# A change to a kernel

A Trainium2 kernel in Tile. Each change is traced through the code before it is run; then its result is given, and at the end why.

## The inputs

From the reference program:

~~~python
kernel_name = 'mk_conv_seq_d2_conv_nchw512_f4ee38'
~~~

The reference program's inputs, by name, type and shape:

~~~text
x: float32 [8, 512, 32, 32]
L0_conv_gn_weight: float32 [512]
L0_conv_gn_bias: float32 [512]
L0_conv_w_qkv: float32 [1536, 512]
L0_conv_b_qkv: float32 [1536]
L0_conv_w_proj: float32 [512, 512]
L0_conv_b_proj: float32 [512]
L1_conv_gamma: float32 [512]
L1_conv_beta: float32 [512]
L1_conv_q_w: float32 [512, 512]
L1_conv_q_b: float32 [512]
L1_conv_k_w: float32 [512, 512]
L1_conv_k_b: float32 [512]
L1_conv_v_w: float32 [512, 512]
L1_conv_v_b: float32 [512]
L1_conv_p_w: float32 [512, 512]
L1_conv_p_b: float32 [512]
~~~

## The kernel

This version passes the check below. Parts that the changes do not touch are left out, as marked.

~~~python
from contextlib import ExitStack
import concourse.bass as bass
import concourse.tile as tile
from concourse import mybir
from concourse.bass import ds, ts
from concourse.masks import make_identity
from concourse._compat import with_exitstack
F32 = mybir.dt.float32
I32 = mybir.dt.int32
AF = mybir.ActivationFunctionType
ALU = mybir.AluOpType
AX = mybir.AxisListType
# ... lines 13 to 19 stand in the diff
def two_attention_blocks_kernel(
    ctx: ExitStack,
    tc: tile.TileContext,
    x: bass.AP,
# ... lines 24 to 27 left out
):
    nc = tc.nc
    B, C, T = x.shape
    KC = C // P
    HT = T // 2
    NS = T // P
    const = ctx.enter_context(tc.tile_pool(name="const", bufs=1))
    small = ctx.enter_context(tc.tile_pool(name="small", bufs=3))
# ... lines 36 to 43 left out
    def matmul(*args, **kw):
        tc.keep_in_program_order(nc.tensor.matmul(*args, **kw))
    def transpose(*args):
        tc.keep_in_program_order(nc.tensor.transpose(*args))
# ... lines 48 to 54 left out
    dram = ctx.enter_context(tc.tile_pool(name="dram", bufs=1, space=bass.MemoryType.DRAM))
    products = {n: dram.tile([C, C], F32, name=f"product_{n}") for n in "mz"}
    weights = {"q": w[0], "k": w[1], "v": w[2], "p": w[3], **products}
    class GroupNorm:
        def __init__(self, layer, uid, pinned=False, halves=False):
# ... lines 60 to 62 left out
        def half_stats(self, c, half, xh):
            if self.st[c] is None:
                self.st[c] = small.tile([P, 2, 6], F32, tag="bnst", bufs=8, name=f"bnst_{self.uid}_{c}")
            stats = nc.vector.bn_stats(self.st[c][:, half, :], xh)
# ... lines 67 to 70 left out
        def stats(self, c, xt):
# ... lines 72 to 88 left out
        def affine(self, ps):
            self.over_group(ps, self.dv)
            ve = small.tile([P, KC], F32, tag="ve", name=f"ve_{self.uid}")
            nc.vector.tensor_scalar(ve, ps, EPS, None, ALU.add)
            rstd = small.tile([P, KC], F32, tag="rstd", name=f"rstd_{self.uid}")
            nc.gpsimd.tensor_tensor(rstd, ve, mhalf, ALU.pow)
            self.s = small.tile([P, KC], F32, tag="s", bufs=4, name=f"s_{self.uid}")
# ... lines 96 to 98 left out
            self.b = small.tile([P, KC], F32, tag="b", bufs=4, name=f"b_{self.uid}")
            nc.gpsimd.tensor_tensor(self.b, pcols(f"gn_b{self.layer}"), ms, ALU.subtract)
        def apply(self, engine, dst, src, c):
            s, b = self.s[:, c : c + 1], self.b[:, c : c + 1]
            if engine is nc.scalar:
                tc.keep_in_program_order(nc.scalar.activation(dst, src, AF.Identity, bias=b, scale=s))
            else:
                engine.tensor_scalar(dst, src, s, b, ALU.mult, ALU.add)
    def left_sums(lo, hi, s124, add, sub):
        n = len(lo)
        s1, s2, s4 = ([f(j) for j in range(n)] for f in s124)
        a11, a21, a12, a22 = [l[0] for l in lo], [l[1] for l in lo], [h[0] for h in hi], [h[1] for h in hi]
        steps = [lambda j=j: add(s1[j], a21[j], a22[j]) for j in range(n)]
        steps += [lambda j=j: sub(s2[j], s1[j], a11[j]) for j in range(n)]
        steps += [lambda j=j: sub(a21[j], a11[j], a21[j]) for j in range(n)]
        steps += [lambda j=j: sub(s4[j], a12[j], s2[j]) for j in range(n)]
        return {1: a11, 2: a12, 3: s4, 4: a22, 5: s1, 6: s2, 7: a21}, steps
    def right_sums(lo, hi, t124, sub):
        n = len(lo)
        t1, t2, t4 = ([f(j) for j in range(n)] for f in t124)
        b11, b12, b21, b22 = [l[0] for l in lo], [l[1] for l in lo], [h[0] for h in hi], [h[1] for h in hi]
        steps = [lambda j=j: sub(t1[j], b12[j], b11[j]) for j in range(n)]
        steps += [lambda j=j: sub(t2[j], b22[j], t1[j]) for j in range(n)]
        steps += [lambda j=j: sub(b12[j], b22[j], b12[j]) for j in range(n)]
        steps += [lambda j=j: sub(t4[j], b21[j], t2[j]) for j in range(n)]
# ... lines 124 to 129 stand in the diff
        rowpool = ctx.enter_context(tc.tile_pool(name="rows", bufs=3, space=bass.MemoryType.DRAM))
        stretches = B * (2 * KC + 1)
        all_rows = dram.tile([stretches, 2, 4, P], F32, name="all_rows")
        taken = []
        apool = ctx.enter_context(tc.tile_pool(name="kept", bufs=2, space=bass.MemoryType.DRAM))
        spool = ctx.enter_context(tc.tile_pool(name="spill", bufs=2, space=bass.MemoryType.DRAM))
        ps_acc = ctx.enter_context(tc.tile_pool(name="ps_acc", bufs=2, space=bass.MemoryType.PSUM))
        def big_tile(name, shape=(P, T)):
            return big.tile(list(shape), F32, tag="big", name=name)
        def pair_tile(name):
            return big_tile(name, (P, 2, HT))
        def acc_tile(name):
            return ps_acc.tile([P, HT], F32, tag="acc", name=name)
        ps_pools = []
        ps_stack = ctx.enter_context(ExitStack())
        def psum_pools(stage, bufs):
            finish()
            ps_stack.close()
            ps_pools[:] = [
                ps_stack.enter_context(
                    tc.tile_pool(name=f"ps_{stage}_{n}", bufs=bufs, space=bass.MemoryType.PSUM)
                ) for n in "abc"
            ]
        def load_x(b, c, what):
            t = big_tile(f"{what}_{b}_{c}")
            nc.sync.dma_start(t, x[b, c * P : (c + 1) * P, :])
            return t
        background = []
        def run_background(n):
            for _ in range(min(n, len(background))):
                background.pop(0)()
        tail = []
        def finish():
            while tail:
                tail.pop(0)()
        def wino(uid, mm, done, middle=(6, 2, 5, 7), hooks=(), after=(), back=2):
            hooks = list(hooks)
            ps, t1, u2, u3 = {}, {}, {}, {}
            bank = {1: "a", 2: "a", 6: "b", 7: "b", 4: "b", 5: "c", 3: "c"}
            def u_tile(what, i):
                return upool.tile([P, HT], F32, tag=f"{what}{i}", bufs=2 if what == "t" else 1, name=f"{what}{i}_{uid}")
# ... lines 171 to 173 left out
            def step(p):
                n = bank[p]
                for i in range(2):
                    start = (n, i) not in ps
                    if start:
                        ps[n, i] = ps_pools["abc".index(n)].tile([P, HT], F32, tag="ps", name=f"ps{n}{i}_{uid}")
                    mm(p, i, ps[n, i], start)
                    if p == 1:
                        t1[i] = u_tile("t", i)
                        nc.scalar.copy(t1[i], ps["a", i])
                    elif p == 2:
                        done(i, 0, 0, ps["a", i], None)
                    elif p == 6:
                        upper(u2, i, "u")
                    elif p == 7:
                        upper(u3, i, "w")
                        done(i, 1, 1, ps["c", i], u3[i])
                    elif p == 4:
                        done(i, 1, 0, ps["b", i], t1[i])
                    elif p == 3:
                        done(i, 0, 1, ps["c", i], u2[i])
                run_background(back)
                for f in hooks.pop(0) if hooks else ():
# ... lines 197 to 201 left out
            tail.extend([lambda: step(4), lambda: step(3), *after])
        wdram = {n: dram.tile([P, 7, 2, C // 2], F32, name=f"sums_{n}") for n in weights}
        def weight_factors(t):
            return {p: t[:, ORDER.index(p), :, :] for p in range(1, 8)}
        def prepare(n):
# ... lines 207 to 209 left out
            for p, kh, mh in ((1, 0, 0), (7, 0, 1), (4, 1, 1), (2, 1, 0)):
                load = nc.sync.dma_start(f[p], half(kh, mh))
                if n == "v":
                    tc.keep_in_program_order(load)
            _, steps = left_sums(
                [(f[1], f[7])], [(f[2], f[4])], (lambda j: f[5], lambda j: f[6], lambda j: f[3]),
                lambda *a: tc.keep_in_program_order(nc.vector.tensor_add(*a)),
                lambda *a: tc.keep_in_program_order(nc.vector.tensor_sub(*a)),
# ... lines 218 to 224 stand in the diff
                u = wpool.tile([P, 4, 7, P], F32, tag="w", name=f"prepare2_{n}")
                u = [u[:, i, :, :] for i in range(4)]
            else:
                u = [big_tile(f"prepare2_{n}_{i}", (P, 7, P)) for i in range(4)]
# ... lines 229 to 231 left out
            for dst, x, y, op in (
                (s1, a21, a22, ALU.add), (s2, s1, a11, ALU.subtract), (s3, a11, a21, ALU.subtract),
                (s4, a12, s2, ALU.subtract),
            ):
                tc.keep_in_program_order(engine.tensor_tensor(dst, x, y, op))
            for j, f in enumerate((a11, a12, s4, a22, s1, s2, s3)):
# ... lines 238 to 246 left out
        def load_weight(pin=lambda ins: ins):
            if uses:
                n = uses.pop(0)
                t = wpool.tile([P, 7 * C], F32, tag="w", name=f"w_{n[0]}_{len(uses)}")
                if isinstance(n, tuple):
# ... lines 252 to 254 left out
                    pin(nc.sync.dma_start(t, wdram2[n[0]][:, 4 * i : 4 + 3 * i]))
                else:
                    t = t.rearrange("p (i k m) -> p i k m", i=7, k=2)
                    pin(nc.sync.dma_start(t, wdram[n]))
                loaded.append((n, t))
        def weight_part(n):
            name, t = loaded.pop(0)
            assert name == n
# ... lines 263 to 270 stand in the diff
                [lambda j, t=t: t[:, j, :] for t in tiles], sub,
            )
        def by_channel(wf, hf, uid, done, **kw):
            def mm(p, i, ps, start):
                for k in range(2):
                    matmul(ps, wf[p][:, k, ts(i, P)], hf[p][k], start=start and k == 0, stop=k == 1, skip_group_check=True)
            wino(uid, mm, done, **kw)
        def by_token(wf, hf, name, **kw):
            out = [big_tile(f"{name}_{j}", (P, 2, C)) for j in range(NS // 2)]
            def mm(p, i, ps, start):
                for jj in range(2):
                    for k in range(2):
                        matmul(
                            ps[:, ts(jj, C // 2)], hf[p][k][:, ts(2 * i + jj, P)], wf[p][:, k, :],
                            start=start and (jj, k) == (0, 0), stop=(jj, k) == (1, 1), skip_group_check=True,
                        )
            def done(i, r, c, ps, u):
                dst = out[2 * c + i][:, :, ts(r, C // 2)]
                src = ps.rearrange("p (a b) -> p a b", a=2)
                if u is None:
                    nc.scalar.copy(dst, src)
                else:
                    nc.vector.tensor_add(dst, src, u.rearrange("p (a b) -> p a b", a=2))
            wino(name, mm, done, **kw)
            return out
        def biased(out, bias):
            def done(i, r, c, ps, u):
                oc = 2 * r + i
                dst = out[oc][:, ts(c, HT)]
                if u is None:
                    nc.scalar.activation(dst, ps, AF.Identity, bias=bias[:, oc : oc + 1])
                else:
                    nc.vector.scalar_tensor_tensor(dst, ps, bias[:, oc : oc + 1], u, ALU.add, ALU.add)
            return done
        def channel_tiles(name):
            return [big_tile(f"{name}_{c}") for c in range(KC)]
        def conv(wf, hf, bias, name, **kw):
# ... lines 308 to 317 stand in the diff
                def make(engine=engine, ops=((t1, b12, b11), (t2, b22, t1), (t3, b22, b12), (t4, b21, t2))):
                    for dst, x, y in ops:
                        pin(engine.tensor_tensor(dst, x, y, ALU.subtract))
                steps.append(make)
            return f, steps
        def query_factors(f, uid):
            t = big_tile(f"inner_{uid}", (P, 4, 2 * P))
            s1, s2, s3, s4 = (t[:, i, :] for i in range(4))
            a11, a21, a12, a22 = (f[k][:, ts(i, 2 * P)] for k in range(2) for i in range(2))
            for dst, x, y, op in (
                (s1, a21, a22, ALU.add), (s2, s1, a11, ALU.subtract), (s3, a11, a21, ALU.subtract),
                (s4, a12, s2, ALU.subtract),
            ):
                tc.keep_in_program_order(nc.gpsimd.tensor_tensor(dst, x, y, op))
            return {1: a11, 2: a12, 3: s4, 4: a22, 5: s1, 6: s2, 7: s3}
        def inner_steps(uid, parity, k, mm, add, y, x, extra, after7, final, early=()):
# ... lines 334 to 339 left out
            def put(dst, n, at):
                if x is None:
                    (d,) = dst
                    nc.scalar.copy(d, ps[n])
                else:
                    add(dst, ps[n], x(*at))
            def step(j):
                if j == 1:
# ... lines 348 to 350 left out
                    nc.scalar.copy(ps["b"], ps["a"])
                elif j == 6:
                    mm(ps["b"], 6, False)
                    put([keep_tmp("u2", "u")], "b", (0, 1))
                    extra(0, 1, True, False)
                elif j == 2:
# ... lines 357 to 387 left out
        def conv2(n, f, bias, name, hooks=(), after=(), by_tokens=False):
# ... lines 389 to 397 left out
            def add(dst, ps, x):
# ... lines 399 to 408 left out
            def more(dst, x, y, r, cc):
                (d,), (x,), (y,) = (blocks([at], r, cc) for at in (dst, x, y))
                nc.gpsimd.tensor_tensor(d, x, y, ALU.add)
            def biased_half(i, c):
                if bias is not None:
                    for r in range(2):
                        oc = 2 * i + r
                        t = out[oc][:, ts(c, HT)]
                        tc.keep_in_program_order(nc.scalar.activation(t, t, AF.Identity, bias=bias[:, oc : oc + 1]))
            def pair(s, products, y, x, final):
                def written(r, cc):
                    to = blocks(y, r, cc)
                    if s < 3 or bias is None:
# ... lines 422 to 424 left out
                def mm(ps, j, start):
                    for i, p in enumerate(products):
                        wt = w[:, i, j - 1, :]
                        if not by_tokens:
                            matmul(ps[:, i, :], wt, f[p][j], start=start and i == 0, stop=True, skip_group_check=True)
                            continue
                        for h in range(2):
                            matmul(
                                ps[:, i, ts(h, P)], f[p][j][:, ts(h, P)], wt,
                                start=start and (i, h) == (0, 0), stop=True, skip_group_check=True,
                            )
                def extra(r, cc, read, done):
                    if products == (7,):
                        if read:
                            more((0, 1), (0, 1), (1, 1), r, cc)
                        if done:
                            more((1, 1), (1, 0), (1, 1), r, cc)
                inner_steps(
                    f"{name}_{s}", s % 2, len(products), mm, add, written, x and (lambda *at: blocks(x, *at)),
                    extra, hooks.pop(0) if hooks else (), final,
                )
            weights2 = [weight_part((n, 0))]
            pair(0, (1, 5), [(1, 0), (1, 1)], None, [])
            pair(1, (2, 6), [(0, 0), (0, 1)], [(1, 0), (1, 0)], [load_weight, lambda: biased_half(0, 0)])
            weights2.append(weight_part((n, 1)))
# ... lines 450 to 456 stand in the diff
                for i in range(4):
                    matmul(
                        sums[ts(i, 32), t, :, :], ones, totals[t][:, :, ts(i, P)],
                        start=t == 0, stop=t == n - 1, skip_group_check=True,
                    )
            rows = all_rows[len(taken) : len(taken) + n]
            taken.extend(totals)
            line = rpool.tile([P, 2, 2, P], F32, tag="line", bufs=1, name=f"line_{uid}")[:, :n]
            queue = direct or nc.sync
            lines = lambda d: d.rearrange("t j i n -> i (t j) n"), line[0:P:32].rearrange("p t a b -> p (t a) b")
            if direct:
# ... lines 468 to 474 stand in the diff
                flat = lambda t: t.rearrange("t j i n -> (t j i n)").rearrange("(p m) -> p m", p=P)
                queue.dma_start(cols, flat(raw_rows))
                recs = small.tile([P, 16], F32, tag="recs", name=f"recs_{uid}")[:, : n * 8]
                nc.vector.reciprocal(recs, cols)
                queue.dma_start(flat(rows), recs)
            if across:
                r = pair_tile(f"r_{uid}")
                for j in range(2):
                    row = rows[0, j : j + 1].rearrange("j i n -> j (i n)")
                    queue.dma_start(r[:, j, :], row.to_broadcast([P, HT]))
            else:
                r = rpool.tile([P, 2, HT], F32, tag="r", bufs=1, name=f"r_{uid}")[:, :n]
                for j in range(2):
                    row = rows[:, j : j + 1].rearrange("t o i n -> o t (i n)")
                    queue.dma_start(r[ts(j, 64)], row.to_broadcast([64, n, HT]))
            return r
# ... lines 491 to 502 stand in the diff
                            matmul(
# ... lines 504 to 518 stand in the diff
                            matmul(
                                av[ts(j, 64), :], v(s, 2 * hp + j),
# ... lines 521 to 530 stand in the diff
                    nc.scalar.copy(dst, av)
                    totals.append(total)
                    if hp < KC - 1 or store:
                        if tb == 0:
                            continue
                        dst = a[hp].rearrange("p (t n) -> p t n", t=2)
# ... lines 537 to 561 stand in the diff
            def blocks(at, r, cc):
                return [e[at[1], cc, at[0]][:, :, ts(r, 2 * P)]]
            def add(dst, ps, x):
                nc.vector.tensor_add(dst[0], ps, x[0])
            def more(dst, x, y, r, cc):
# ... lines 567 to 582 stand in the diff
                    for i in range(2):
                        matmul(
                            ps[:, i, :], f[p][j][:, ts(i, P)], g2[p][j], start=start and i == 0, stop=True, skip_group_check=True
                        )
                def extra(r, cc, read, written):
                    if p == 6 and written:
                        more((0, 1), (1, 0), (1, 1), r, cc)
                    if p == 7 and written:
                        more((1, 1), (1, 0), (1, 1), r, cc)
                inner_steps(
                    f"{uid}_{s}", s % 2, 2, mm, add, lambda *at: blocks(y, *at), x and (lambda *at: blocks(x, *at)),
# ... lines 594 to 614 stand in the diff
            def mm(p, i, ps, start):
                for k in range(4):
                    matmul(
                        ps, zf[p][k // 2][:, k % 2, ts(i, P)], ef[p][k], start=start and k == 0, stop=k == 3, skip_group_check=True
                    )
            def done(i, row, c, ps, u):
                oc = 2 * row + i
                o = acc_tile(f"o_{uid}_{oc}_{c}") if (row, c) == (1, 1) else ps
                if u is not None:
                    nc.vector.tensor_add(o, ps, u)
                nc.vector.tensor_mul(o, o, r[:, c, :])
                xh = xt[oc][:, ts(c, HT)]
# ... lines 627 to 634 stand in the diff
        def ps_tile(n, name):
            return acc_tile(name) if n == "acc" else ps_pools["abc".index(n)].tile([P, HT], F32, tag="ps", name=name)
        def spread(f, n):
# ... lines 638 to 645 stand in the diff
                for o in range(KC):
                    transpose(pt[o][:, ts(kc, P)], wt[kc][:, ts(o, P)], ident[0])
            spread(lambda o, copy: tc.keep_in_program_order(copy(t[o], pt[o])), KC)
            return t
        def product(lhs, rhs, nm, hooks=(), bank="a"):
            hooks = dict(hooks)
            ts_ = [pair_tile(f"prod{nm}_{h}") for h in range(2)]
            for ic in range(KC):
                ps = ps_tile(bank, f"ps_w{nm}_{ic}")
                for kc in range(KC):
                    matmul(ps, lhs[kc][:, ts(ic, P)], rhs[kc], start=(kc == 0), stop=(kc == KC - 1))
                    if ic * KC + kc in hooks:
                        hooks[ic * KC + kc]()
                nc.scalar.copy(ts_[ic // 2][:, ic % 2, :], ps)
                if ic % 2:
                    nc.sync.dma_start(
                        products[nm][ts(ic // 2, C // 2), :].rearrange("(kc p) o -> p kc o", p=P), ts_[ic // 2]
                    )
        def bias_products(lhs):
            n = len(lhs)
            ps = acc_tile("ps_bias")
            for kc in range(KC):
                for i, (m, vec) in enumerate(lhs):
                    matmul(ps[32 * i : 32 * i + 1, :], pcol(vec, kc), m[kc], start=(kc == 0), stop=(kc == KC - 1))
            row = big_tile("bias_rows")
            rows = dram.tile([n, C], F32, name="bias_rows_dram")
            for i in range(n):
                nc.vector.tensor_copy(row[32 * i : 32 * i + 1, :C], ps[32 * i : 32 * i + 1, :])
            nc.sync.dma_start(rows, row[0 : 32 * n : 32, :C])
            cols = const.tile([P, n, KC], F32, name="bias_cols")
            for i in range(n):
# ... lines 677 to 690 stand in the diff
            hf, steps = image_factors(h0, "h0_0")
            def normed():
                norm.affine(acc_tile("gvar_0_0")[:, :KC])
                for c in range(KC):
                    norm.apply(nc.scalar if c % 2 else nc.gpsimd, h0[c], h0[c], c)
# ... lines 696 to 703 stand in the diff
            for n in "qk":
                background.extend(first[n][1])
            v = by_token(weight_factors(first["v"][0]), hf, "v0_0", middle=(2, 5, 6, 7), back=4)
            finish()
            run_background(len(background))
# ... lines 709 to 711 left out
            background.extend(lambda c=c: norm1.stats(c, x1[c]) for c in range(len(x1)))
            q = conv(weight_factors(first["q"][0]), hf, pcols("bq0"), "q0_0")
            keep2("q", first["q"][0])
            keep2("k", first["k"][0])
            t, steps = prepare("m")
            k = conv(weight_factors(first["k"][0]), hf, pcols("bk0"), "k0_0", hooks=[[], [], [], [], steps])
            finish()
# ... lines 719 to 725 stand in the diff
            keep2("p", p0)
            keep("p", p0)
            bias = bias_products([(wk, "bq1"), (raw_p, "bv1"), (raw_p0, "bv0")])
            product(wv, raw_p, "z", bank="b")
            norm1.affine(acc_tile("gvar_0_1")[:, :KC])
# ... lines 731 to 738 stand in the diff
                ],
            }
            return lambda s, head: v[s // 2][:, s % 2, ts(head, 64)], q, k, norm1, later
# ... lines 742 to 744 left out
        def load_again(b, c, what):
            t = big_tile(f"{what}_{b}_{c}")
            nc.sync.dma_start(t, spills[b][c])
            return t
        def all_background():
            run_background(len(background))
        def begun(load, norm, b, what):
            t = [None] * KC
            def start(c):
                t[c] = load(b, c, what)
# ... lines 755 to 758 left out
        def factors_ahead(h, loads, applies, uid):
            made, hooks = {}, [[] for _ in range(5)]
            def begin():
                for f in loads:
                    f()
                hf, t = image_factors(h, uid)
                made["inner"], inner = inner_factors(hf, uid)
                hooks[1] += applies[:1]
                hooks[2] += [applies[1], inner[0], *t[:2]]
                hooks[3] += [*applies[2:], inner[1], *t[2:4]]
                hooks[4] += [*inner[2:4], lambda: background.extend([*t[4:6], *inner[4:6], *t[6:], inner[6]])]
            hooks[0].append(begin)
            return hooks, made
        def projection(b, af, xt, hooks=()):
            norm = GroupNorm(1, f"1_{b}", pinned=b > 0)
            stats, rest = [], []
            def residual(i, r, c, ps, u):
                oc = 2 * r + i
                xh = xt[oc][:, ts(c, HT)]
                tc.keep_in_program_order(
# ... lines 779 to 790 left out
            def store():
# ... lines 792 to 794 left out
            by_channel(
                weight("p"), af, f"p_{b}", residual, middle=(5, 6, 7, 2), hooks=[[], [], hooks, [], [add_rest]],
                after=[load_weight, store],
            )
            return norm, stats
        def projection2(b, inner, hooks):
# ... lines 801 to 805 left out
            def store():
# ... lines 807 to 809 left out
            stats = [lambda c=c: norm.stats(c, xt[c]) for c in range(KC)]
# ... lines 811 to 844 left out
        def layer1_scores(b, inner, hooks=()):
# ... lines 846 to 848 left out
            gf, gsteps = left_sums(
                [halves(t) for t in g[:2]], [halves(t) for t in g[2:]], [lambda j, t=t: t[:, j, :] for t in stiles],
                lambda *a: tc.keep_in_program_order(nc.vector.tensor_add(*a)),
                lambda *a: tc.keep_in_program_order(nc.vector.tensor_sub(*a)),
            )
            return gf, gsteps
        def layer1_rest(b, inner, gf, gsteps, stats, hooks, ahead):
            first = query_factors(gf[1], f"1_1_{b}")
            total, ef = scores1(inner, gf, gsteps, first, f"1_{b}", stats)
            state = {}
            def sums():
                state["r"] = reciprocals([total], f"1_{b}", True, nc.sync)
            z = by_token(
                weight("z"), hf, f"z1_{b}", hooks=[*hooks, [sums]], back=3,
                after=[load_weight, lambda: background.extend(zsteps)],
# ... lines 864 to 866 left out
            stiles = [big_tile(f"sz{i}_{b}", (P, 2, 2, C // 2)) for i in (1, 2, 4)]
# ... lines 868 to 873 left out
        here = lambda *t: tc.keep_in_program_order(nc.vector.tensor_sub(*t))
        x1, plan = None, {}
        for b in range(B):
            extra = [[] for _ in range(2 * 2 * KC)]
            for i, fs in later.items():
                extra[i] += fs
            later = {}
            last = b + 1 == B
            if b > 0:
                h, uid = x1, f"h1_{b - 1}"
            else:
                h, loads, applies = begun(load_x, norm0, 1, "h0")
                uid = "h0_1"
                for f in loads:
                    f()
                plan = {2 * c + 3: [f] for c, f in enumerate(applies)}
# ... lines 890 to 905 stand in the diff
            psum_pools(f"attention_{b}", 1)
            if last:
                scaled, _ = attention0(b, q, k, v, a, extra)
                for f in steps[4:7]:
# ... lines 910 to 912 left out
                for f in ih:
                    f()
                norm1, stats = projection(b, af, xt, [*scaled, steps[7]])
                gf, gsteps = layer1_scores(b - 1, inner)
                _, _, mean, affine = norm_hooks(norm1, f"1_{b}")
                h, loads, applies = begun(load_again, norm1, b, "h1")
                ahead = [loads, *([f] for f in applies)]
                layer1_rest(b - 1, inner, gf, gsteps, stats, [[], mean, [], affine], ahead)
# ... lines 921 to 928 stand in the diff
                gf, gsteps = layer1_scores(b - 1, inner)
                h, loads, applies = begun(load_x, norm0, b + 1, "h0")
                ahead, made = factors_ahead(h, loads, applies, f"h0_{b + 1}")
                ahead[0][:0], ahead[3][:0] = scaled[:1], scaled[1:]
                layer1_rest(b - 1, inner, gf, gsteps, [], [[]] * 4, ahead)
                v, norm0 = values(b + 1, made["inner"])
                inner = made["inner"]
            else:
# ... lines 937 to 948 stand in the diff
                q_hooks[0] += [ia[1], *t[2:4], ia[2]]
                q_hooks[1] += [ia[3], *t[4:6]]
                q_hooks[3] += [ia[4]]
                p_hooks[0] += [*t[6:], ia[5], ia[6]]
            q_hooks, p_hooks = ([[] for _ in range(4)] for _ in range(2))
            q, k = keys_and_queries(
                b + 1, inner, norm0, [lambda c=c: load_a(c) for c in range(KC)], [factors_of_a], q_hooks
            )
            x1, plan = projection2(b, inner_a, p_hooks)
        hf, steps = image_factors(h, f"h1_{B - 1}")
        inner, sums2 = inner_factors(hf, f"h1_{B - 1}")
        for f in steps + sums2:
            f()
        gf, gsteps = layer1_scores(B - 1, inner)
        layer1_rest(B - 1, inner, gf, gsteps, [], [[]] * 4, ())
        finish()
        assert len(taken) == stretches
        every = big_tile("every_row", (P, stretches * 8))
        nc.sync.dma_start(every, all_rows.rearrange("s j i n -> (s j i n)").rearrange("(p m) -> p m", p=P))
        good = small.tile([P, 2], F32, tag="good", name="good")
        for i, (op, limit, within) in enumerate(
            ((ALU.min, RECIPROCALS_MIN, ALU.is_ge), (ALU.add, RECIPROCALS_MAX, ALU.is_le))
        ):
            extreme = small.tile([P, 1], F32, tag="extreme", name=f"extreme{i}")
            nc.vector.tensor_reduce(extreme, every, AX.X, op)
# ... lines 974 to 978 left out
        nc.vector.tensor_scalar(flag, ps[0:1, 0:1], -1.0, float(P), ALU.mult, ALU.add)
    def general_path(b, ctx):
        imgs = ctx.enter_context(tc.tile_pool(name="gimg", bufs=1))
        qkpool = ctx.enter_context(tc.tile_pool(name="gqka", bufs=1))
        work = ctx.enter_context(tc.tile_pool(name="gwork", bufs=2))
        ps_sc = ctx.enter_context(tc.tile_pool(name="gps_sc", bufs=2, space=bass.MemoryType.PSUM))
        ps_acc = ctx.enter_context(tc.tile_pool(name="gps_acc", bufs=2, space=bass.MemoryType.PSUM))
        wpool = ctx.enter_context(tc.tile_pool(name="gw", bufs=2))
        ident = qkpool.tile([P, P], F32, tag="ident", name="g_ident")
        make_identity(nc, ident)
# ... lines 989 to 993 left out
            return ps_acc.tile([P, HT], F32, tag="acc", name=name)
# ... lines 995 to 1052 left out
        for hp in range(KC):
# ... lines 1054 to 1103 left out
def kernel(**inputs):
# ... lines 1105 to 1108 left out
    B, C, H, W = x.shape
    NH, KC = 8, C // P
# ... lines 1111 to 1131 left out
    args = [nc.dram_tensor(n, a.shape, mybir.dt.from_np(a.dtype), kind="ExternalInput").ap() for n, a in arrays.items()]
    args.append(nc.dram_tensor("out", (B, C, H * W), F32, kind="ExternalOutput").ap())
# ... lines 1134 to 1137 left out
~~~

## The check

Each version is built for the chip and then run in the instruction-level simulator with its race detector on. The run must end, and the outputs must be finite and agree with the reference within bounds. A version can fail by a data race, a semaphore race, a deadlock, NaN or inf, wrong values, a read of memory that it has not written, or a refusal by the build. The simulator fills memory that was never written with NaN and refuses most reads of bytes that still belong to an earlier tile. Tile gives a tile its slot at its first write; tiles of one tag take their slots in the order in which the code first writes them, while other ready work may be reordered; a deadlock over slots is found when the kernel is built.

## Change 1, to the kernel above

~~~diff
--- before.py
+++ after.py
@@ -13,7 +13,7 @@
 P = 128
 EPS = 1e-5
 ORDER = (1, 5, 2, 6, 7, 3, 4)
-NBIG = 34
+NBIG = 26
 RECIPROCALS_MIN, RECIPROCALS_MAX = 1e-20, 1e20
 PARAMS = ["gn_w0", "gn_b0", "bq0", "bk0", "bv0", "bp0", "gn_w1", "gn_b1", "bq1", "bk1", "bv1", "bp1"]
 @with_exitstack
@@ -124,6 +124,8 @@
         return {1: b11, 2: b21, 3: b22, 4: t4, 5: t1, 6: t2, 7: b12}, steps
     def main_path(ctx):
         big = ctx.enter_context(tc.tile_pool(name="big", bufs=NBIG))
+        epool = ctx.enter_context(tc.tile_pool(name="epool", bufs=1))
+        exps = epool.tile([P, 9, 2, HT], F32, tag="exps", name="exps")
         wpool = ctx.enter_context(tc.tile_pool(name="wpool", bufs=3))
         upool = ctx.enter_context(tc.tile_pool(name="upool", bufs=1))
         rpool = ctx.enter_context(tc.tile_pool(name="rpool", bufs=2))
@@ -218,7 +220,7 @@
             )
             return t, steps
         def keep(n, t):
-            nc.sync.dma_start(wdram[n], t)
+            return nc.sync.dma_start(wdram[n], t)
         wdram2 = {n: dram.tile([P, 7, 7, P], F32, name=f"sums2_{n}") for n in "qkmvp"}
         def keep2(n, t, engine=nc.gpsimd):
             if engine is nc.gpsimd:
@@ -263,8 +265,8 @@
             return t
         def weight(n):
             return weight_factors(weight_part(n))
-        def image_factors(h, uid, sub=nc.vector.tensor_sub):
-            tiles = [pair_tile(f"t{i}_{uid}") for i in (1, 2, 4)]
+        def image_factors(h, uid, sub=nc.vector.tensor_sub, slots=()):
+            tiles = [exps[:, i] for i in slots] or [pair_tile(f"t{i}_{uid}") for i in (1, 2, 4)]
             halves = lambda t: (t[:, :HT], t[:, HT:])
             return right_sums(
                 [halves(t) for t in h[:2]], [halves(t) for t in h[2:]],
@@ -308,10 +310,13 @@
             out = channel_tiles(name)
             by_channel(wf, hf, name, biased(out, bias), **kw)
             return out
-        def inner_factors(hf, uid, pin=lambda ins: ins, engine=nc.gpsimd):
-            f, steps = {}, []
+        def inner_factors(hf, uid, pin=lambda ins: ins, engine=nc.gpsimd, slots=()):
+            f, steps, slots = {}, [], list(slots)
             for p in ORDER:
-                t = big_tile(f"inner{p}_{uid}", (P, 4, 2 * P))
+                if slots:
+                    t = exps[:, slots.pop(0)].rearrange("p j (k n) -> p (j k) n", k=2)
+                else:
+                    t = big_tile(f"inner{p}_{uid}", (P, 4, 2 * P))
                 t1, t2, t3, t4 = (t[:, i, :] for i in range(4))
                 b11, b12, b21, b22 = (hf[p][k][:, ts(i, 2 * P)] for k in range(2) for i in range(2))
                 f[p] = {1: b11, 2: b21, 3: b22, 4: t4, 5: t1, 6: t2, 7: t3}
@@ -450,7 +455,7 @@
             pair(2, (7,), [(1, 0)], [(0, 1)], [lambda: biased_half(1, 1)])
             pair(3, (3, 4), [(0, 1), (1, 0)], [(0, 1), (1, 0)], [load_weight, *after])
             return out
-        def reciprocals(totals, uid, across, direct=None):
+        def reciprocals(totals, uid, across, direct=None, copy=nc.vector.tensor_copy):
             n = len(totals)
             sums = acc_tile(f"sums_{uid}")[:, : n * 2 * P].rearrange("p (t a b) -> p t a b", t=n, a=2)
             for t in range(n):
@@ -468,7 +473,7 @@
                 nc.vector.reciprocal(line, sums)
                 queue.dma_start(lines[0](rows), lines[1])
             else:
-                nc.vector.tensor_copy(line, sums)
+                copy(line, sums)
                 raw_rows = rowpool.tile([n, 2, 4, P], F32, tag=f"rows{n}", name=f"rows_{uid}")
                 queue.dma_start(lines[0](raw_rows), lines[1])
                 cols = small.tile([P, 16], F32, tag="cols", name=f"cols_{uid}")[:, : n * 8]
@@ -491,12 +496,16 @@
         def attention0(b, q, k, v, a, extra, store=None):
             n = 0
             scaled, totals, behind = [], [], []
+            sums, due = [], {}
+            after_sc, whole = exps[:, 4], lambda lo, hi: exps[:, lo:hi].rearrange("p s j n -> p (j n) s")
             for hp in range(KC):
                 for tb in (0, 1) if hp < KC - 1 or store else (1, 0):
                     uid = f"0_{b}_{hp}_{tb}"
                     total = pair_tile(f"sum_{uid}")
-                    es = []
-                    for s in range(NS):
+                    flat = total.rearrange("p j n -> p (j n)")
+                    stretch = n // NS
+                    es = [exps[:, s + s // 4] for s in range(NS)]
+                    for s, e in enumerate(es):
                         sc = ps_pools[(0, 2, 1)[n % 3]].tile([P, 2, HT], F32, tag="sc", name=f"sc_{uid}_{s}")
                         n += 1
                         for j in range(2):
@@ -504,15 +513,19 @@
                                 sc[:, j, :], k[hp][ts(j, 64), ts(s, P)], q[hp][ts(j, 64), ts(tb, HT)],
                                 start=True, stop=True,
                             )
-                        e = pair_tile(f"e_{uid}_{s}")
                         nc.scalar.activation(e, sc, AF.Exp, scale=(C // 8) ** -0.5)
-                        if s == 1:
+                        if store:
+                            if s == 3:
+                                nc.vector.tensor_reduce(after_sc.rearrange("p j n -> p (j n)"), whole(0, 4), AX.X, ALU.add)
+                            elif s == NS - 1:
+                                nc.vector.tensor_reduce(flat, whole(4, 9), AX.X, ALU.add)
+                        elif s == 1:
                             nc.vector.tensor_add(total, es[0], e)
                         elif s > 1:
                             nc.vector.tensor_add(total, total, e)
-                        es.append(e)
-                    for f in extra.pop(0) if extra else ():
+                    for f in [*sums, *(extra.pop(0) if extra else ())]:
                         f()
+                    sums = []
                     av = acc_tile(f"av_{uid}")
                     for s in range(NS):
                         for j in range(2):
@@ -521,10 +534,10 @@
                                 es[s][:, j, :], start=(s == 0), stop=(s == NS - 1),
                             )
                     after = extra.pop(0) if extra else []
-                    if not (store and hp == KC - 1):
+                    if store:
+                        after = [*after, *due.pop(stretch, ())]
+                    else:
                         after, scaled = [*scaled, *after], []
-                    elif tb == 1:
-                        after, scaled = [*after, *scaled], []
                     for f in after:
                         f()
                     dst = a[hp][:, ts(tb, HT)]
@@ -537,25 +550,28 @@
                     else:
                         dst = dst.rearrange("p (t n) -> p t n", t=1)
                     direct = store is None and (hp, tb) == (KC - 1, 0)
-                    engine = nc.gpsimd if hp == KC - 1 and not direct else nc.vector
+                    engine = nc.gpsimd if store or hp == KC - 1 and not direct else nc.vector
                     scaled = []
                     def scale(hp=hp, dst=dst, totals=totals, uid=uid, direct=direct, engine=engine, scaled=scaled):
-                        r = reciprocals(totals, uid, False, nc.scalar if direct else None)
+                        copy = nc.scalar.copy if store and hp < KC - 1 else nc.vector.tensor_copy
+                        r = reciprocals(totals, uid, False, nc.scalar if direct else None, copy)
                         scaled.append(lambda: tc.keep_in_program_order(engine.tensor_tensor(dst, dst, r, ALU.mult)))
                         if store:
                             scaled.append(lambda: store(hp))
                     totals = []
-                    if store and hp == KC - 1:
+                    if not store:
+                        scale()
+                    elif hp < KC - 1:
+                        sums.append(scale)
+                        due[stretch + 2] = scaled
+                    else:
                         behind.append(scale)
-                    else:
-                        scale()
-            assert not extra
+            assert not extra and not sums and not due
             return scaled, behind
         def scores1(f, gf, gsteps, first, uid, stats):
             scale = C**-0.5
-            e = {(c, cc, r): pair_tile(f"e_{uid}_{c}{cc}{r}") for r in range(2) for c in range(2) for cc in range(2)}
+            e = {(c, cc, r): exps[:, 5 * r + 2 * c + cc] for r in range(2) for c in range(2) for cc in range(2)}
             total = pair_tile(f"sum_{uid}")
-            parts = [pair_tile(f"sum{r}_{uid}") for r in range(2)]
             g2 = {1: first}
             def factors(p):
                 g2[p] = query_factors(gf[p], f"{p}_{uid}")
@@ -567,16 +583,15 @@
                 tc.keep_in_program_order(
                     nc.gpsimd.tensor_tensor(blocks(dst, r, cc)[0], blocks(x, r, cc)[0], blocks(y, r, cc)[0], ALU.add)
                 )
-            def exps(r, c):
+            def exponentials(r, c):
                 for cc in (1, 0):
                     nc.scalar.activation(e[c, cc, r], e[c, cc, r], AF.Exp, scale=scale)
-            def add_up(r, c):
-                on = lambda dst, x, y: lambda: tc.keep_in_program_order(nc.gpsimd.tensor_tensor(dst, x, y, ALU.add))
-                if r == c:
-                    return [on(parts[r], e[c, 0, r], e[c, 1, r])]
+            def add_up(r):
+                every = exps[:, 5 * r : 5 * r + 4].rearrange("p s i n -> p n (s i)")
                 return [
-                    *(on(parts[r], parts[r], e[c, cc, r]) for cc in range(2)),
-                    on(total[:, r, :], parts[r][:, 0, :], parts[r][:, 1, :]),
+                    lambda n=n: tc.keep_in_program_order(
+                        nc.vector.tensor_reduce(total[:, r, ts(n, P)], every[:, ts(n, P), :], AX.X, ALU.add)
+                    ) for n in range(HT // P)
                 ]
             def product(s, p, y, x, before, small, after7=(), final=()):
                 def mm(ps, j, start):
@@ -594,21 +609,20 @@
                     extra, after7, final, [lambda: background.extend(small), *(lambda q=q: factors(q) for q in before)],
                 )
             product(0, 1, (1, 0), None, [2], stats[:3] + gsteps[:2])
-            product(1, 2, (0, 0), (1, 0), [5], gsteps[2:4], (), [lambda: exps(0, 0)])
+            product(1, 2, (0, 0), (1, 0), [5], gsteps[2:4], (), [lambda: exponentials(0, 0)])
             product(2, 5, (1, 1), None, [6, 4], gsteps[4:] + stats[3:5])
             product(3, 6, (1, 0), (1, 0), [7, 3], [])
             product(4, 7, (1, 0), (1, 0), [], stats[5:7])
-            product(5, 3, (0, 1), (0, 1), [], stats[7:10] + add_up(0, 0), [lambda: exps(1, 1)], [lambda: exps(0, 1)])
+            product(5, 3, (0, 1), (0, 1), [], stats[7:10], [lambda: exponentials(1, 1)], [lambda: exponentials(0, 1)])
             product(
-                6, 4, (1, 0), (1, 0), [], stats[10:] + add_up(1, 1) + add_up(0, 1), (),
-                [lambda: exps(1, 0), lambda: background.extend(add_up(1, 0) + steps)],
+                6, 4, (1, 0), (1, 0), [], stats[10:] + add_up(0), (),
+                [lambda: exponentials(1, 0), lambda: background.extend(add_up(1) + steps)],
             )
             t = [[pair_tile(f"t{n}_{uid}_{cc}") for cc in range(2)] for n in (1, 2, 4)]
-            engines = [nc.vector] * 4 + [nc.gpsimd] * 4
             fs, steps = right_sums(
                 [(e[0, cc, 0], e[0, cc, 1]) for cc in range(2)], [(e[1, cc, 0], e[1, cc, 1]) for cc in range(2)],
                 [lambda cc, n=n: t[n][cc] for n in range(3)],
-                lambda *a: engines.pop(0).tensor_tensor(*a, ALU.subtract),
+                lambda *a: tc.keep_in_program_order(nc.gpsimd.tensor_tensor(*a, ALU.subtract)),
             )
             return total, {p: [x[:, i, :] for x in fs[p] for i in range(2)] for p in fs}
         def values1(b, zf, ef, r, xt, uid, hooks):
@@ -627,8 +641,8 @@
                 nc.vector.scalar_tensor_tensor(xh, o, obias[1][:, oc : oc + 1], xh, ALU.add, ALU.add)
                 nc.sync.dma_start(out[b, oc * P : (oc + 1) * P, ts(c, HT)], xh)
             wino(f"av_{uid}", mm, done, middle=(2, 5, 6, 7), hooks=hooks, back=4)
-        def raw(n, i):
-            ts_ = [pair_tile(f"raw{n}_{h}") for h in range(2)]
+        def raw(n, i, slot=None):
+            ts_ = [pair_tile(f"raw{n}_{h}") if slot is None else exps[:, slot + h] for h in range(2)]
             for kc in range(KC):
                 nc.sync.dma_start(ts_[kc // 2][:, kc % 2, :], w[i, ts(kc, P), :])
             return [ts_[kc // 2][:, kc % 2, :] for kc in range(KC)]
@@ -638,8 +652,8 @@
             for i in range(n):
                 f(i, nc.scalar.copy if i % 2 else nc.vector.tensor_copy)
         ident = []
-        def natural(wt, nm, banks):
-            ts_ = [pair_tile(f"nat{nm}_{h}") for h in range(2)]
+        def natural(wt, nm, banks, slot):
+            ts_ = [exps[:, slot + h] for h in range(2)]
             t = [ts_[o // 2][:, o % 2, :] for o in range(KC)]
             pt = [ps_tile(banks[o // 2], f"tr_w{nm}_{o}") for o in range(KC)]
             for kc in range(KC):
@@ -677,14 +691,14 @@
                 nc.sync.dma_start(cols[:, i, :], rows[i].rearrange("(c p) -> p c", p=P))
             return [cols[:, i, :] for i in range(n)]
         def prologue():
-            ident.append(big_tile("ident", (P, P)))
+            ident.append(exps[:, 4, 0, :P])
             make_identity(nc, ident[0])
-            raw_k = raw("k", 5)
-            raw_q = raw("q", 4)
+            raw_k = raw("k", 5, 0)
+            raw_q = raw("q", 4, 2)
             h0 = [load_x(0, c, "h0") for c in range(KC)]
             first = {n: prepare(n) for n in "vqk"}
-            wk = natural(raw_k, "k", ("a", "b"))
-            wq = natural(raw_q, "q", ("c", "acc"))
+            wk = natural(raw_k, "k", ("a", "b"), 5)
+            wq = natural(raw_q, "q", ("c", "acc"), 7)
             norm = GroupNorm(0, "0_0", pinned=True)
             for c in range(KC):
                 norm.stats(c, h0[c])
@@ -696,8 +710,8 @@
             product(
                 wq, wk, "m", {6: lambda: norm.group_mean(acc_tile("gmean_0_0")[:, :KC]), 9: normed},
             )
-            raw_v = raw("v", 6)
-            raw_p = raw("p", 7)
+            raw_v = raw("v", 6, 0)
+            raw_p = raw("p", 7, 2)
             for f in first["v"][1]:
                 f()
             background.extend(steps)
@@ -719,7 +733,7 @@
             p0, p0_steps = prepare("p")
             raw_p0 = raw("p0", 3)
             keep2("m", t)
-            wv = natural(raw_v, "v", "bc")
+            wv = natural(raw_v, "v", "bc", 7)
             norm1.group_mean(acc_tile("gmean_0_1")[:, :KC])
             for f in p0_steps:
                 f()
@@ -731,8 +745,8 @@
             t, steps = prepare("z")
             load = lambda: load_weight(tc.keep_in_program_order)
             later = {
-                1: steps, 2: [lambda: keep("z", t), load, load], 5: [load],
-                12: [
+                3: steps, 4: [lambda: tc.keep_in_program_order(keep("z", t)), load], 8: [load], 12: [
+                    load,
                     lambda: tc.keep_in_program_order(nc.vector.tensor_copy(ubias, bias[0])),
                     lambda: tc.keep_in_program_order(nc.vector.tensor_add(obias[1], bias[1], pcols("bp1"))),
                     lambda: tc.keep_in_program_order(nc.vector.tensor_add(obias[0], bias[2], pcols("bp0"))),
@@ -890,16 +904,15 @@
             for i, fs in plan.items():
                 extra[i] += fs
             a = channel_tiles(f"a0_{b}")
-            hf, t = image_factors(h, uid, here)
+            on_pool = lambda *t: tc.keep_in_program_order(nc.gpsimd.tensor_tensor(*t, ALU.subtract))
+            hf, t = image_factors(h, uid, here if last else on_pool)
             inner, ih = inner_factors(hf, uid, tc.keep_in_program_order)
-            V = nc.vector
             af, steps = image_factors(a, f"a_{b}", here)
             if last:
                 plan = {9: t[:2], 11: t[2:4], 13: [*t[4:6], *steps[:2]], 15: [*t[6:], *steps[2:4]]}
             else:
                 plan = {
-                    9: [*t[:2], lambda: ih[0](V)], 11: [*t[2:4], lambda: ih[1](V), lambda: ih[3](V)],
-                    13: [lambda: ih[2](V)], 15: t[4:],
+                    9: [*t[:2], ih[0]], 11: [*t[2:4], ih[1], ih[3]], 13: [ih[2], *t[4:6], ih[4]], 15: [*t[6:], ih[5]],
                 }
             for i, fs in plan.items():
                 extra[i] += fs
@@ -921,8 +934,7 @@
                 break
             kept = apool.tile([KC, P, T], F32, tag="kept", name=f"kept_{b}")
             scaled, behind = attention0(b, q, k, v, a, extra, lambda hp: nc.sync.dma_start(kept[hp], a[hp]))
-            for f in ih[4:]:
-                f()
+            ih[6]()
             psum_pools(f"products_{b}", 2)
             tail.extend(behind)
             if b > 0:
@@ -937,12 +949,12 @@
                 v, norm0 = values(1, inner, [[], [], [], [lambda: [f() for f in scaled]]])
             again = [None] * KC
             def load_a(c):
-                again[c] = big_tile(f"again_{b}_{c}")
+                again[c] = exps[:, c].rearrange("p j n -> p (j n)")
                 nc.sync.dma_start(again[c], kept[c])
             inner_a = {}
             def factors_of_a():
-                af, t = image_factors(again, f"a_{b}")
-                f, ia = inner_factors(af, f"a_{b}", tc.keep_in_program_order)
+                af, t = image_factors(again, f"a_{b}", slots=(5, 6, 7))
+                f, ia = inner_factors(af, f"a_{b}", tc.keep_in_program_order, slots=(8, 4))
                 inner_a.update(f)
                 for f in (*t[:2], ia[0]):
                     f()
~~~

### Trace

1. Hunks in order.
   - `NBIG` goes from 34 to 26, and a new pool `epool` holds one tile `exps` of `[P, 9, 2, HT]`.
   - `keep` returns its DMA.
   - `image_factors` and `inner_factors` accept `slots`.
   - `reciprocals` accepts `copy`.
   - `attention0` puts its exponentials in `exps`, sums them with `tensor_reduce`, and delays `scale`.
   - `scores1` puts `e` in `exps` and drops `parts`.
   - `raw`, `natural` and `ident` use `exps` slots.
   - `later` and `plan` indices move.
   - The image and inner sums move to GpSimd.
   - `load_a` and `factors_of_a` use `exps`.

2. Space. `NS = T // P`, and `s + s // 4` must end at slot 8, so NS = 8, T = 1024 and HT = 512. A big tile is 4096 bytes. Eight removed give back 32768, and `exps` takes 9·2·512·4 = 36864. Net growth is 4096 bytes. The visible large pools are big 106496, `exps` 36864, wpool 3·14336 = 43008, upool's t, u and w tags about 16384, and rpool 2048 + 4096. These add to 208896 of the roughly 212992 usable that the Trainium skill's SBUF page gives. Const and small tiles must fit in about 4096; their shown tiles are tens to hundreds of bytes, but several are left out. The total cannot be closed, and nothing printed exceeds the limit.

3. Slots in attention. For s = 0..7 the list `exps[:, s + s // 4]` gives 0,1,2,3,5,6,7,8. At s = 3 the reduce reads `whole(0, 4)` and writes slot 4. At s = 7 it reads `whole(4, 9)`, which is slots 4..8, so the earlier sum plus e4..e7. The sum is complete and counts each exponential once. Is slot 4 read before it is written? The s = 3 branch precedes s = 7 in the same stretch. The view `p (j n) s` has 1024 outputs per partition with s innermost, and `AX.X` reduces that; `flat` has 1024. All is fp32 SBUF on VectorE. Legal.

4. Next stretch rewriting slot 0. Its `activation` comes after the `av` matmuls and the reduce of the earlier stretch in code, so the tracked WAR dependency points backwards. The tracked waits on `exps` only go to earlier instructions, and no slot release of `exps` is involved because `exps` is never recycled. There is neither a cycle nor an unordered pair.

5. Delayed scale. With `store`, stretches run 0..7. At stretch 1 (hp 0, tb 1) `sums.append(scale)` and `due[3] = scaled` hold the same list object that the default `scaled=scaled` captures. At stretch 2 `sums` runs before `av` and fills it, and at stretch 3 `due.pop(3)` runs the multiply and the store. The middle trip is 3 → 4 → 5, the last 5 → 6 → 7. Stretch 7 goes to `behind`. The final assert sees all empty. `r` has `bufs=1`: written at 2, read at 3, written again at 4. It holds.
   `after = [*after, *due.pop(...)]` runs after the list exists and is filled, so the lambda set is not empty.

6. `copy(line, sums)` with `nc.scalar.copy` reads PSUM and writes SBUF, which ScalarE may do. `sums` is written on all four 32-partition groups. The multiplier on GpSimd has `dst` and `r` in SBUF, so no PSUM operand reaches GpSimd.

7. `scores1`. Slots `5*r + 2*c + cc` are 0..3 and 5..8. `every` merges (s i): steps 1024 and 512 with counts 4 and 2 make one step of 512, count 8. Each output adds c, cc and i, the same eight terms as the former `parts`. Does a right sum overwrite `e[0,cc,1]` before it is added? The background queue is first in, first out, and `add_up(0)` then `add_up(1) + steps` put the reduces first. The local function `exps` was renamed `exponentials`, so the tile's name is not shadowed.

8. Prologue. raw_k takes 0-1, raw_q 2-3, ident 4, wk 5-6, wq 7-8. raw_v overwrites 0-1 and raw_p 2-3 after the transposes. wv overwrites 7-8 after `product(wq, wk, "m")`. wk stays in 5-6 for `bias_products`. ident in slot 4 survives until the last `natural`. Every read meets the right bytes.

9. `plan` for a middle image: index 9 runs t[:2] then ih[0] (p 1); 11 runs t[2:4], ih[1] (p 5, t1) and ih[3] (p 6, t2); 13 runs ih[2], t[4:6], ih[4] (p 7, b12 rewritten just before); 15 runs t[6:], ih[5] (p 3, b22); `ih[6]` (p 4, t4) follows. Each source is ready. `later` keeps its four load calls as three: earlier three (`load, load` and one), now one each at 4, 8 and 12. All come before index 15.

10. Reload of a. `load_a` fills slots 0..3, the sums take 5,6,7, and the inner factors 8 and 4: nine distinct slots. Slots for `pair_tile` are [P,2,HT] and the inner view is [P,4,256]; both agree. For b > 0 the last readers of `e` are matmuls of `values1`, whose tail is issued by `finish()` before `keys_and_queries`. The next attention follows `psum_pools`, which calls `finish()`, so projection2's readers are also issued first. The hidden lines of `wino` are not guessed.

11. Deadlock over big slots, the chief worry with 26. In attention at index 15: q and k 2, a 2 to 3, v 4, h 4, t 3, ih 6, totals 2, so about 24. In `scores1` the eight `e` moved out and eight slots went, so the rest keeps the same limit, minus two `parts`. In queries, first pair: v 4, k 4, q 2, h with t and inner 14, then ia[2] makes 25. Formerly again 4, two t and two more ia made 33 of 34, so the margin of one is unchanged. With t4 written nine have moved against eight lost.

12. Prologue count during the k conv: v, q, k 12, h and t 7, x1 at most 4, about 23. `keep2` on GpSimd takes wpool. raw_p0 comes after `finish()`, when h is free. This stays under 26.

13. Weighing. The riskiest new access is `load_a` into slots that held `e`; the dependency on earlier readers and the `finish()` order close it. What stays open is the SBUF total and a slot count in left-out code, either a build failure. No fault is shown by the printed lines, so the forecast is a pass.

Verdict before the run: it passes the check (chance of passing: 76 in 100).

### Result

The version passed the check.

## Why change 1 passed

A near version deadlocked:

~~~text
DeadlockException: Deadlock detected!
Tile inner1_a_0_1688 (needed by I-1697, InstTensorTensor from kernel.py::322) is waiting for a slot of tag 'big' of pool 'big' (bufs=26); all of that tag's slots are held by again_0_0_1605, again_0_1_1607, again_0_2_1609, again_0_3_1611, h0_1_0_725, h0_1_1_727, h0_1_2_729, h0_1_3_731, inner1_h0_1_740, inner2_h0_1_742, inner3_h0_1_745, inner4_h0_1_746, inner5_h0_1_741, inner6_h0_1_743, inner7_h0_1_744, k0_1_0_1528, k0_1_1_1529, k0_1_2_1530, k0_1_3_1531, t1_a_0_1685, t2_h0_1_738, t4_h0_1_739, v0_1_0_1323, v0_1_1_1324, v0_1_2_1325, v0_1_3_1326.
[cut]
~~~

From that version to this one:

~~~diff
--- before.py
+++ after.py
@@ -266,6 +266,6 @@
         def weight(n):
             return weight_factors(weight_part(n))
-        def image_factors(h, uid, sub=nc.vector.tensor_sub):
-            tiles = [pair_tile(f"t{i}_{uid}") for i in (1, 2, 4)]
+        def image_factors(h, uid, sub=nc.vector.tensor_sub, slots=()):
+            tiles = [exps[:, i] for i in slots] or [pair_tile(f"t{i}_{uid}") for i in (1, 2, 4)]
             halves = lambda t: (t[:, :HT], t[:, HT:])
             return right_sums(
@@ -311,8 +311,11 @@
             by_channel(wf, hf, name, biased(out, bias), **kw)
             return out
-        def inner_factors(hf, uid, pin=lambda ins: ins, engine=nc.gpsimd):
-            f, steps = {}, []
+        def inner_factors(hf, uid, pin=lambda ins: ins, engine=nc.gpsimd, slots=()):
+            f, steps, slots = {}, [], list(slots)
             for p in ORDER:
-                t = big_tile(f"inner{p}_{uid}", (P, 4, 2 * P))
+                if slots:
+                    t = exps[:, slots.pop(0)].rearrange("p j (k n) -> p (j k) n", k=2)
+                else:
+                    t = big_tile(f"inner{p}_{uid}", (P, 4, 2 * P))
                 t1, t2, t3, t4 = (t[:, i, :] for i in range(4))
                 b11, b12, b21, b22 = (hf[p][k][:, ts(i, 2 * P)] for k in range(2) for i in range(2))
@@ -947,10 +950,10 @@
             again = [None] * KC
             def load_a(c):
-                again[c] = big_tile(f"again_{b}_{c}")
+                again[c] = exps[:, c].rearrange("p j n -> p (j n)")
                 nc.sync.dma_start(again[c], kept[c])
             inner_a = {}
             def factors_of_a():
-                af, t = image_factors(again, f"a_{b}")
-                f, ia = inner_factors(af, f"a_{b}", tc.keep_in_program_order)
+                af, t = image_factors(again, f"a_{b}", slots=(5, 6, 7))
+                f, ia = inner_factors(af, f"a_{b}", tc.keep_in_program_order, slots=(8, 4))
                 inner_a.update(f)
                 for f in (*t[:2], ia[0]):
~~~

The place most likely to break is the reload of `a` while the next image's keys and queries still need their factors. The rule is the check's, and the message shows it: a tile needs a free slot of its tag at its first write, and the build stops when the holders cannot be released.

In the near version `load_a` used `big_tile` and `factors_of_a` passed no slots. The message lists 26 holders: four `again`, four `h0_1`, seven `inner…_h0_1`, four `k0_1`, four `v0_1`, `t2_h0_1`, `t4_h0_1` and `t1_a`. The next tile, `inner1_a_0`, found none free. Of these, `k0_1` and `v0_1` are read by the next image's `attention0`, and `again` and `t1_a` feed `projection2(b, inner_a, p_hooks)`, both later in the code. The `h0_1` holders likely wait for query work that comes behind that write; those lines are left out.

Here `again[c] = exps[:, c].rearrange("p j n -> p (j n)")` takes slots 0 to 3, `slots=(5, 6, 7)` takes the three sums, and `slots=(8, 4)` takes the inner factors for p = 1 and 5. So the four `again` and `t1_a` leave the pool, 21 of the listed holders stay, and `inner1_a` asks for no `big` slot. Only five of the seven inner factors of `a` still draw on `big`. The nine slots are distinct, and `exps` is one tile allocated once, so its reuse is ordered by tracked accesses. No program came of the near version.

On a chip. No chip run of this version is shown, and a pass in the simulator leaves that open.

The trace in hindsight. The forecast was right. Steps 10 and 11 decided it: nine distinct slots, and the slot count of `big` taken as the chief worry. The message bears them out at that spot.

Step 9 is false in "keeps its four load calls as three": the old `later` had `load, load` at 2 and one at 5, three in all, and the new one has three.

Step 11's peak of 25 rested on left-out `keys_and_queries` and `conv2` lines, so its margin of one is not shown by any run. Step 2 left the SBUF total open; the build settles that it fits.

To carry over. When a pool's `bufs` is cut to pay for a fixed buffer, count the live tiles of that tag at every later phase, reloads included, and check that enough of them were moved into the fixed buffer.
